# A change to a kernel

A Trainium2 kernel in raw Bass. Each change is traced through the code before it is run; then its result is given, and at the end why.

## The inputs

From the reference program:

~~~python
kernel_name = 'mk_xattn_ffn_d2_seqx_r4_0bff32'
~~~

The reference program's inputs, by name, type and shape:

~~~text
x: float32 [8, 512, 256]
ctx_2048: float32 [8, 1024, 512]
mask_BxS2_ik0: int32 [8, 1024]
L0_xattn_Wq: float32 [256, 1024]
L0_xattn_Wkv: float32 [512, 2048]
L0_xattn_null_kv: float32 [2, 64]
L0_xattn_Wout: float32 [1024, 256]
L0_xattn_ln_scale: float32 [256]
L0_xattn_ln_bias: float32 [256]
L0_ffn_w_gate: float32 [1024, 256]
L0_ffn_w_up: float32 [1024, 256]
L0_ffn_w_down: float32 [256, 1024]
L1_xattn_b: float32 [1]
L1_ffn_w1: float32 [256, 1024]
L1_ffn_b1: float32 [1024]
L1_ffn_w2: float32 [1024, 256]
L1_ffn_b2: float32 [256]
~~~

## The kernel

This version passes the check below. Parts that the changes do not touch are left out, as marked.

~~~python
from contextlib import ExitStack
import numpy as np
import concourse.bass as bass
from concourse import mybir
from concourse.alu_op_type import AluOpType as ALU
F32 = mybir.dt.float32
F32R = mybir.dt.float32r
BF16 = mybir.dt.bfloat16
I32 = mybir.dt.int32
ACT = mybir.ActivationFunctionType
AX_X = mybir.AxisListType.X
P = 128
D = 256
DC = D // P
S = 512
QT = S // P
M = 1024
MT = M // P
C = 512
CC = C // P
SLOT = 1024
HALF = S // 2
def identity(nc, pool, ident, sem):
    nc.gpsimd.memset(ident[:, :], 0.0).then_inc(sem, 1)
    pool.wait_ge(sem, 1)
    nc.gpsimd.affine_select(out=ident[:, :], in_=ident[:, :], compare_op=ALU.not_equal, fill=1.0,
                            base=0, pattern=[[-1, P]], channel_multiplier=1).then_inc(sem, 1)
def alone(eng):
    eng.nop(nofuse=True)
def cross_attention_16(nc, batches, x, ctx, Wq, Wkv, null_kv, Wout, ln_scale, ln_bias, x1):
    HEADS, DH = 16, 64
    INNER = HEADS * DH
    PAIRS = HEADS // 2
# ... lines 34 to 44 stand in the diff
    assert PER_QUAD % 2 == 0 and PER_BATCH % 2 == 0
    class At:
        def __init__(self, b, q, odd, last_quad, final):
            self.b, self.q, self.odd, self.final = b, q, odd, final
            self.last_quad, self.last = last_quad, last_quad and odd == 1
            self.more = not (self.last and final)
            self.par = odd
            self.names = ((LAST if self.more else FINAL) if self.last else ODD) if odd else EVEN
        def even(self):
            return At(self.b, self.q, 0, self.last_quad, self.final)
        def next_quad(self):
            return (0 if self.last_quad else self.q + 1), self.b * QUADS + (self.q + 1)
        def slot(self, name):
# ... lines 58 to 67 stand in the diff
            return self.b * (PAIRS * STEPS) + self.q * (2 * STEPS) + (self.odd * STEPS + s)
        def half(self, h):
            return self.b * (PAIRS * 2) + self.q * 4 + (2 * self.odd + h)
        def bank0(self, s):
            return self.b * BANK0 + self.q * (2 * STEPS + 4) + (self.odd * (STEPS + 2) + s + 1)
        def bank0_norm(self, h):
            return self.b * BANK0 + self.q * (2 * STEPS + 4) + (self.odd * (STEPS + 2) + STEPS + 1 + h)
    def odd_offset(odd):
        return len(EVEN) if odd else 0
    def head_slot(name):
        n = HEAD.index(name)
        return n % 2, n // 2
    def all_pairs(eng, body):
        def quad(b, q, last_quad, final):
            body(At(b, q, 0, last_quad, final))
            body(At(b, q, 1, last_quad, final))
        def batch(b, first, final):
            if first:
                quad(b, 0, False, final)
            with eng.Fori(1 if first else 0, QUADS - 1) as q:
                quad(b, q, False, final)
            quad(b, QUADS - 1, True, final)
        batch(0, True, False)
        if batches > 2:
            with eng.Fori(1, batches - 1) as b:
                batch(b, False, False)
        batch(batches - 1, False, True)
    with ExitStack() as es:
# ... lines 96 to 111 left out
        ctx_in = [sb(f"ctx_in{i}", [P, 2, C]) for i in range(2)]
        cT = [sb(f"cT{i}", [P, CC, M], F32R) for i in "hl"]
        x_in, xn = sb("x_in", [P, QT, D]), sb("xn", [P, QT, D])
        xT = [sb(f"xT{i}", [P, DC, S], F32R) for i in "hl"]
        stats, mv, rstd = ([sb(f"{n}{i}", [P, QT, w]) for i in "xy"] for n, w in (("stats", 6), ("mv", 2), ("rstd", 1)))
        k_raw, q_raw = sb("k_raw", [P, M]), sb("q_raw", [P, 2, S])
        kst = [[sb(f"kst{i}{e}", [P, M], F32R) for e in range(2)] for i in range(2)]
        qs = [[sb(f"qs{i}{w}", [P, 2, S], F32R) for w in "hl"] for i in range(2)]
# ... lines 120 to 131 left out
        oT = sb("oT", [P, PAIRS, S])
# ... lines 133 to 135 left out
        slot = [es.enter_context(nc.psum_tensor(f"a_slot{i}", [P, SLOT], F32)) for i in range(2)]
# ... lines 137 to 143 left out
        slot_full, slot_free = [sem(f"slot_full{i}") for i in range(2)], [sem(f"slot_free{i}") for i in range(2)]
        tb_full, tb_free = [sem(f"tb_full{i}") for i in range(2)], [sem(f"tb_free{i}") for i in range(2)]
# ... lines 146 to 162 left out
        def _(sp):
# ... lines 164 to 171 left out
            def load_context(b, g):
                if not (isinstance(b, int) and b == 0 and g < 2):
# ... lines 174 to 186 left out
            def residual(b):
                if not (isinstance(b, int) and b == 0):
# ... lines 189 to 200 left out
            def body(at):
                if not (at.last_quad and at.final):
                    nq, quad = at.next_quad()
                    if at.last_quad and not at.odd:
# ... lines 205 to 208 left out
                    load_kq(at.pair(2), nq * (2 * P) + at.odd * P)
                    if not at.odd:
# ... lines 211 to 221 left out
        def _(pool):
# ... lines 223 to 243 left out
            def split_kq(pair, par, k_slot, q_slot):
                pool.wait_ge(slot_free[k_slot[0]], k_slot[1] + 1)
                alone(pool)
                for e in range(2):
                    nc.gpsimd.tensor_scalar(kst[par][e][:, :], k_raw[:, :], 1.0, 0.0, ALU.mult, ALU.add
                                            ).then_inc(k_hi, 1)
                pool.wait_ge(slot_free[q_slot[0]], q_slot[1] + 1)
                alone(pool)
                split(q_raw[:, :, :], [t[:, :, :] for t in qs[par]], q_split, pair * 2)
# ... lines 253 to 270 left out
            split_kq(0, 0, head_slot("K1'"), head_slot("Q'"))
            split_weights_kq(1)
            def body(at):
                if at.last and at.more:
                    root(0, at.b + 1)
                if at.more:
                    split_kq(at.pair(1), 1 - at.par, at.slot("K1'"), at.slot("Q'"))
                if not (at.last_quad and at.final):
                    split_weights_kq(at.pair(2))
                    if not at.odd:
                        i, n = at.slot("V1")
# ... lines 282 to 288 left out
        def _(pe):
            def acquire(where):
                i, n = where
                pe.wait_ge(slot_free[i], n)
# ... lines 293 to 319 left out
            def queries(where, pair):
                pe.wait_ge(wq_split, pair * 2 + 2)
                out = acquire(where)
                for e in range(2):
                    for c in range(DC):
                        both = [w[:, c * 2 + e, :, :].rearrange("p r d -> p (r d)") for w in wq]
                        mm = three(out[:, e * S:(e + 1) * S], both, [t[:, c, :] for t in xT], c == 0, c == DC - 1)
                mm.then_inc(slot_full[where[0]], 1)
            def values(where, quad, i):
                if i == 0:
                    pe.wait_ge(wv_split, quad * 2 + 2)
                out = acquire(where)
                for t in range(4):
                    m = (4 * i + t) * P
                    for c in range(CC):
                        mm = three(out[:, t * 256:(t + 1) * 256], [a[:, c, m:m + P] for a in cT],
                                   [w[:, c, :] for w in wv], c == 0, c == CC - 1)
                mm.then_inc(slot_full[where[0]], 1)
            def null_scores(where, b):
                pe.wait_ge(slot_free[where[0]], where[1] + 1)
# ... lines 340 to 342 left out
                        mm = three(tb[0][:, t * HEADS:(t + 1) * HEADS], [a[:, c, t * P:(t + 1) * P] for a in xT],
                                   [w[:, c, :] for w in wn], c == 0, c == DC - 1)
                mm.then_inc(tb_full[0], 1)
            def scores(where, pair, par, s):
                t, e = s // 2, s % 2
                if s == 0:
                    pe.wait_ge(k_lo, pair * 2 + 2)
                    pe.wait_ge(q_split, pair * 2 + 2)
                out = acquire(where)
                for n in range(2):
                    for w in range(2):
                        mm = nc.tensor.matmul(out[:, n * 512:(n + 1) * 512], qs[par][w][:, e, t * P:(t + 1) * P],
                                              kst[par][e][:, n * 512:(n + 1) * 512], start=(w == 0), stop=(w == 1))
                mm.then_inc(slot_full[where[0]], 1)
            def transposes(at, s):
                i, n = at.score_slot(s)
                pe.wait_ge(slot_free[i], n + 1)
                for k in range(2):
                    pe.wait_ge(tb_free[k], at.bank0(s) if k == 0 else at.step(s))
                    for j in range(4):
                        m = (4 * k + j) * P
                        mm = nc.tensor.transpose(tb[k][:, j * P:(j + 1) * P], p[s % 2][:, m:m + P], ident[:, :])
                    mm.then_inc(tb_full[k], 1)
            def weighted_values(at, h, quarter):
# ... lines 367 to 378 stand in the diff
                        mm = nc.tensor.matmul(pv[h][e * DH:(e + 1) * DH, 0:HALF], v[:, k, col:col + DH], pt[h][:, e, k, :],
                                              start=(k == 0), stop=(k == MT - 1))
                if quarter == 3:
                    mm.then_inc(pv_done, 1)
            def spread_norms(at, h):
                pe.wait_ge(r_done, at.half(h) * 3 + 3)
                pe.wait_ge(tb_free[0], at.bank0_norm(h))
                out = tb[0][:, :].rearrange("p (w q) -> p w q", w=2)
                for w in range(2):
                    for t in range(2):
                        src = rmat[:, h, w, 2 * t:2 * t + 2, :].rearrange("p e d -> p (e d)")
                        mm = nc.tensor.transpose(out[:, w, t * P:(t + 1) * P], src, ident[:, :])
                mm.then_inc(tb_full[0], 1)
            def output(at):
                where = at.slot("OUT")
                out = acquire(where)
                pe.wait_ge(norm_done, at.half(2))
                for t in range(QT):
                    for j in range(PAIRS):
                        mm = nc.tensor.matmul(out[:, t * D:(t + 1) * D], oT[:, j, t * P:(t + 1) * P], wout[:, j, :],
                                              start=(j == 0), stop=(j == PAIRS - 1))
                mm.then_inc(slot_full[where[0]], 1)
            pe.wait_ge(ident_done, 2)
            for g in range(4):
                context_slot(head_slot(f"C{g}"), 0, g)
            x_slot(head_slot("X"), 0)
            for n in range(2):
                keys(head_slot(f"K{n}'"), 0, n)
            queries(head_slot("Q'"), 0)
# ... lines 408 to 419 stand in the diff
                        if s == 4:
# ... lines 421 to 450 stand in the diff
            def filled(where):
                i, n = where
                act.wait_ge(slot_full[i], n + 1)
                return slot[i]
            def copy_k(where, pair, n):
                src = filled(where)
                if n == 0:
                    act.wait_ge(k_lo, pair * 2)
                    act.wait_ge(k_hi, pair * 2)
                nc.scalar.copy(k_raw[:, n * 512:(n + 1) * 512], src[:, 0:512]).then_inc(slot_free[where[0]], 1)
            def copy_q(where, pair):
                src = filled(where)
                act.wait_ge(q_split, pair * 2)
                nc.scalar.copy(q_raw[:, :, :], src[:, :].rearrange("p (e m) -> p e m", e=2)
# ... lines 465 to 470 stand in the diff
            def store_turned(at, s):
                act.wait_ge(tb_full[0], at.bank0(s) + 1)
                h, t, e = s // 4, (s // 2) % 2, s % 2
                nc.scalar.copy(pt[h][:, e, 0:4, t * P:(t + 1) * P],
                               tb[0][:, :].rearrange("p (k q) -> p k q", k=4)).then_inc(tb_free[0], 1)
            def null_exponent(at, h):
                act.wait_ge(z_done, at.half(h) + 1)
                nc.scalar.activation(p0[:, 4 * h:4 * h + 4], zb[:, 4 * h:4 * h + 4], ACT.Exp).then_inc(p0_done, 1)
            def copy_norm(at, h):
                act.wait_ge(tb_full[0], at.bank0_norm(h) + 1)
                act.wait_ge(norm_done, at.half(h))
                nc.scalar.copy(rb[:, :, :], tb[0][:, :].rearrange("p (w q) -> p w q", w=2)).then_inc(tb_free[0], 1)
            def copy_hi(where, dst, c):
                src = filled(where)[:, :].rearrange("p (c m) -> p c m", c=c)
                nc.scalar.copy(dst, src).then_inc(hi_done, 1)
            for g in range(4):
                copy_hi(head_slot(f"C{g}"), cT[0][:, :, g * 256:(g + 1) * 256], CC)
            copy_hi(head_slot("X"), xT[0][:, :, :], DC)
            for n in range(2):
                copy_k(head_slot(f"K{n}'"), 0, n)
            copy_q(head_slot("Q'"), 0)
            exponent(head_slot("S0'"), 0, 0)
# ... lines 493 to 500 stand in the diff
                        if s == 4:
# ... lines 502 to 531 stand in the diff
                    if at.more:
                        exponent(at.slot("S0'"), at.step(8), 0)
            all_pairs(act, body)
        @block.vector
        def _(dve):
            def filled(where):
                i, n = where
                dve.wait_ge(slot_full[i], n + 1)
                return slot[i]
            def maximum(where, step, s, par):
                src = filled(where)
                nc.vector.tensor_reduce(negmax[:, s:s + 1], src[:, :], AX_X, ALU.max, negate=True
                                        ).then_inc(max_done, 1)
                dve.wait_ge(max_done, step + 1)
                nc.vector.tensor_scalar(bias[:, s:s + 1], negmax[:, s:s + 1], SCALE, neg_null[par][:, s:s + 1],
                                        ALU.mult, ALU.min).then_inc(bias_done, 1)
            def store_turned(at, s):
                dve.wait_ge(tb_full[1], at.step(s) + 1)
                h, t, e = s // 4, (s // 2) % 2, s % 2
                nc.vector.tensor_copy(pt[h][:, e, 4:8, t * P:(t + 1) * P],
                                      tb[1][:, :].rearrange("p (k q) -> p k q", k=4)).then_inc(tb_free[1], 1)
            def key_lo(pair, par, e):
                dve.wait_ge(k_hi, pair * 2 + e + 1)
                own, other = slice(e * DH, (e + 1) * DH), slice((1 - e) * DH, (2 - e) * DH)
                nc.vector.tensor_tensor(kst[par][e][other, :], k_raw[own, :], kst[par][e][own, :].bitcast(F32),
                                        ALU.subtract).then_inc(k_lo, 1)
            def null_scores(b):
                fills = b * BANK0
                dve.wait_ge(tb_full[0], fills + 1)
# ... lines 561 to 563 left out
            def null_of_pair(pair_in_batch, pair, par):
                nc.vector.tensor_copy(neg_null[par][:, :].rearrange("p (t e) -> p t e", e=2),
                                      null_all[:, :, bass.ds(pair_in_batch * 2, 2)]).then_inc(null_ready, 1)
                dve.wait_ge(null_ready, pair + 1)
            def null_shift(at, h):
                c = slice(4 * h, 4 * h + 4)
                dve.wait_ge(bias_done, at.step(4 * h + 3) + 1)
                nc.vector.tensor_tensor(zb[:, c], bias[:, c], neg_null[at.par][:, c], ALU.subtract).then_inc(z_done, 1)
            def denominators(at, h):
# ... lines 573 to 575 left out
                i, k = at.score_slot(4 * h + 3)
                dve.wait_ge(slot_free[i], k + 1)
# ... lines 578 to 587 left out
            def normalise(at, h):
                n = at.half(h)
                dve.wait_ge(pv_done, n + 1)
                dve.wait_ge(tb_free[0], at.bank0_norm(h) + 1)
                nc.vector.tensor_tensor(tmp[:, :], pv[h][:, 0:HALF], rb[:, 0, :], ALU.mult).then_inc(tmp_done, 1)
                dve.wait_ge(tmp_done, n + 1)
                dst = oT[:, :, h * HALF:(h + 1) * HALF]
                dst = dst[:, at.q * 2 + at.odd, :] if isinstance(at.q, int) else \
                    dst[:, bass.ds(at.q * 2 + at.odd, 1), :].rearrange("p o n -> p (o n)")
                nc.vector.scalar_tensor_tensor(out=dst, in0=rb[:, 1, :], scalar=null_v[:, 0:1], in1=tmp[:, :],
                                               op0=ALU.mult, op1=ALU.add).then_inc(norm_done, 1)
# ... lines 599 to 611 left out
            def normalise_x(b):
                dve.wait_ge(rstd_done[0], b * 2 + 2)
                if not (isinstance(b, int) and b <= 1):
# ... lines 615 to 619 left out
            def write_lo(where, b, g):
                parts = [t[:, :, g * 256:(g + 1) * 256] for t in cT] if g < 4 else [t[:, :, :] for t in xT]
                src = filled(where)[:, :].rearrange("p (c m) -> p c m", c=CC if g < 4 else DC)
                dve.wait_ge(hi_done, b * 5 + (g + 1))
                nc.vector.tensor_tensor(parts[1], src, parts[0].bitcast(F32), ALU.subtract
                                        ).then_inc(slot_free[where[0]], 1)
            def normalise_y(at):
                i, n = at.slot("OUT")
                dve.wait_ge(slot_free[i], n + 1)
                statistics(1, [yn[:, t, :] for t in range(QT)], 1e-6, at.b)
                dve.wait_ge(rstd_done[1], at.b * 2 + 2)
                for t in range(QT):
                    ins = nc.vector.tensor_scalar(yn[:, t, :], yn[:, t, :], mv[1][:, t, 0:1], rstd[1][:, t, :],
                                                  ALU.subtract, ALU.mult)
                ins.then_inc(yn_done, 1)
            dve.wait_ge(const_loaded, 7 * 16)
            nc.vector.tensor_tensor(wq_null.rearrange("p c (h d) -> p (c h) d", h=HEADS),
                                    wq_all.rearrange("p c (h d) -> p (c h) d", h=HEADS),
                                    null_k[:, :].unsqueeze(1).to_broadcast([P, DC * HEADS, DH]), ALU.mult
                                    ).then_inc(null_done, 1)
            dve.wait_ge(null_done, 1)
            nc.vector.tensor_reduce(wn_raw[:, :, :].rearrange("p c h -> p (c h)"),
                                    wq_null.rearrange("p c (h d) -> p (c h) d", h=HEADS), AX_X, ALU.add
                                    ).then_inc(null_done, 1)
            dve.wait_ge(null_done, 2)
            nc.vector.tensor_copy(wn[0][:, :, :], wn_raw[:, :, :]).then_inc(null_done, 1)
            dve.wait_ge(null_done, 3)
            nc.vector.tensor_tensor(wn[1][:, :, :], wn_raw[:, :, :], wn[0][:, :, :].bitcast(F32), ALU.subtract
                                    ).then_inc(null_done, 1)
            x_statistics(0)
            normalise_x(0)
            for g in range(5):
                write_lo(head_slot(f"C{g}" if g < 4 else "X"), 0, g)
            for e in range(2):
# ... lines 654 to 678 stand in the diff
                            null_of_pair(at.q * 2 + (at.odd + 1), nxt, 1 - at.par)
                    if s == 5:
                        denominators(at, 0)
                    if s == 6:
# ... lines 683 to 701 stand in the diff
    F = 1024
    FC = F // P
    ROUND = 1.5 * 2.0 ** 23
    TAIL = 3
    with ExitStack() as es:
        def sb(name, shape, dt=F32):
            return es.enter_context(nc.sbuf_tensor("b_" + name, shape, dt))
        def sem(name):
            return es.enter_context(nc.semaphore("b_" + name))
        ident, identb, ones = sb("ident", [P, P]), sb("identb", [P, P], BF16), sb("ones", [P, P])
        raw = [sb(f"raw{i}", [P, 2048]) for i in range(3)]
        wsum, wmean, wscale = sb("wsum", [P, 3]), sb("wmean", [P, 3]), sb("wscale", [P, 3])
        wq = [sb(f"wq{i}", [P, 2048], BF16) for i in range(3)]
        wT = [sb(f"wT{i}", [P, 2048], BF16) for i in range(3)]
        x_in = [sb(f"x_in{i}", [P, QT, D]) for i in range(2)]
        xn, xr = sb("xn", [P, QT, D]), sb("xr", [P, QT, D])
        xq, xqT = sb("xq", [P, QT, D], BF16), sb("xqT", [P, QT, D], BF16)
        stats, mv, rstd, half = sb("stats", [P, QT, 6]), sb("mv", [P, QT, 2]), sb("rstd", [P, QT, 1]), sb("half", [P, QT, 1])
        xmax, xinv, xs = sb("xmax", [P, QT]), sb("xinv", [P, QT]), sb("xs", [P, QT])
        gscale, uscale = sb("gscale", [P, QT]), sb("uscale", [P, QT])
        sg = [sb(f"sg{i}", [P, F]) for i in range(2)]
        h = [sb(f"h{i}", [P, F]) for i in range(2)]
        hs = [sb(f"hs{i}", [P, F]) for i in range(2)]
        hq = [sb(f"hq{i}", [P, F], BF16) for i in range(2)]
        hqT = [sb(f"hqT{i}", [P, F], BF16) for i in range(2)]
# ... lines 727 to 831 left out
        def _(act):
            for i, (rows, cols) in enumerate(BLOCKS):
                for part in range(2):
                    act.wait_ge(wT_full, 2 * i + part + 1)
                    nc.scalar.copy(wT[i][:, part * F:(part + 1) * F], hT[:, :]).then_inc(wT_done, 1)
            with act.Fori(0, batches // 2) as k:
                for i in range(2):
                    b = k * 2 + i
                    act.wait_ge(xT_full, b + 1)
                    nc.scalar.copy(xqT[:, :, :].rearrange("p t d -> p (t d)"), xT[:, :]).then_inc(xqT_done, 1)
                    for n in range(QT + 2):
# ... lines 843 to 851 left out
                        if n >= 2:
                            m = n - 2
                            act.wait_ge(hT_full, b * QT + (m + 1))
                            nc.scalar.copy(hqT[m % 2][:, :], hT[:, :]).then_inc(hqT_done, 1)
# ... lines 856 to 955 left out
def cross_attention_8(nc, batches, x2, ctx, mask, b_logit, x3):
    HEADS, DH = 8, 32
    GH = 4
    GROUPS = HEADS // GH
    GD = GH * DH
    STEPS = QT * GH
    US = STEPS // 2
    AHEAD = 2
    OPEN = ["K0'", "K1'", "K2'", "K3'", "Q0'", "Q1'", "S0'", "S1'"]
    EXTRA = {5: "K0'", 7: "K1'", 9: "K2'", 11: "K3'", 12: "Q0'", 13: "Q1'"}
    FILLS = []
    for s in range(STEPS):
        FILLS += [f"S{s + AHEAD}" if s + AHEAD < STEPS else f"S{s + AHEAD - STEPS}'"]
        FILLS += [EXTRA[s]] if s in EXTRA else []
    FINAL = [f"S{s}" for s in range(AHEAD, STEPS)]
    assert len(OPEN) % 2 == 0 and len(FILLS) % 2 == 0
    BIG = 3e38
    class Group:
        def __init__(self, b, g, first, last):
# ... lines 975 to 979 left out
            self.fills = FINAL if self.last else FILLS
        def slot(self, name):
            n = len(OPEN) + self.fills.index(name)
            return n % 2, self.index * (len(FILLS) // 2) + n // 2
        def score_slot(self, s):
            if s >= STEPS:
                return self.slot(f"S{s - STEPS}'")
            if s >= AHEAD:
                return self.slot(f"S{s}")
            n = len(OPEN) - AHEAD + s
            return n % 2, self.index * (len(FILLS) // 2) + n // 2
        def step(self, s):
            return self.index * STEPS + s
# ... lines 993 to 1017 left out
    def wait(eng, semaphore, value):
        if not isinstance(value, int) or value > 0:
            eng.wait_ge(semaphore, value)
    with ExitStack() as es:
# ... lines 1022 to 1035 left out
        qT = [sb(f"qT{g}", [P, GH, S], F32R) for g in range(GROUPS)]
# ... lines 1037 to 1042 left out
        slot = [es.enter_context(nc.psum_tensor(f"c_slot{i}", [P, SLOT], F32)) for i in range(2)]
# ... lines 1044 to 1047 left out
        slot_full, slot_free = [sem(f"slot_full{i}") for i in range(2)], [sem(f"slot_free{i}") for i in range(2)]
        tb_full, tb_free = [sem(f"tb_full{i}") for i in range(2)], [sem(f"tb_free{i}") for i in range(2)]
# ... lines 1050 to 1152 left out
        def _(pe):
            def acquire(where):
                wait(pe, slot_free[where[0]], where[1])
# ... lines 1156 to 1173 left out
            def scores(where, g, s, operands=()):
                for i, n in operands:
                    pe.wait_ge(slot_free[i], n + 1)
                out = acquire(where)
                t, e = s // GH, s % GH
                for n in range(2):
                    mm = nc.tensor.matmul(out[:, n * 512:(n + 1) * 512], qT[g][:, e, t * P:(t + 1) * P],
                                          kT[g][:, e, n * 512:(n + 1) * 512], start=True, stop=True)
                mm.then_inc(slot_full[where[0]], 1)
            def transposes(gr, s):
                pe.wait_ge(exp_done, gr.step(s) + 1)
                for k in range(2):
                    wait(pe, tb_free[k], gr.step(s))
                    for j in range(4):
                        m = (4 * k + j) * P
                        mm = nc.tensor.transpose(tb[k][:, j * P:(j + 1) * P], p[s % 2][:, m:m + P], ident[:, :])
                    mm.then_inc(tb_full[k], 1)
            def weighted_values(b, g, h, unit, k):
                if k == 0:
                    for i in range(2):
                        pe.wait_ge(tb_free[i], unit * US + US)
                    pe.wait_ge(v_loaded[g], b * 16 + 16)
                    wait(pe, scaled, unit - 1)
                for e in range(GH):
                    mm = nc.tensor.matmul(pv[h][e * DH:(e + 1) * DH, 0, :], v[g][:, k, e * DH:(e + 1) * DH],
                                          pt[h][:, e, k, :], start=(k == 0), stop=(k == MT - 1))
                if k == MT - 1:
                    mm.then_inc(pv_done, 1)
# ... lines 1202 to 1209 left out
            for two in range(2):
                turn_queries(open_slot(f"Q{two}'"), 0, two)
            scores(open_slot("S0'"), 0, 0, [open_slot(n) for n in OPEN[:-AHEAD]])
            scores(open_slot("S1'"), 0, 1)
            def body(gr):
                for s in range(STEPS):
                    h = s // US
                    if s + AHEAD < STEPS:
                        scores(gr.score_slot(s + AHEAD), gr.g, s + AHEAD)
                    elif not gr.last:
                        operands = [gr.slot(n) for n in EXTRA.values()] if s + AHEAD == STEPS else []
                        scores(gr.score_slot(s + AHEAD), gr.next_g, s + AHEAD - STEPS, operands)
# ... lines 1222 to 1225 left out
                    if gr.unit_before(h):
                        weighted_values(*gr.unit_before(h), s % US)
# ... lines 1228 to 1233 left out
            for k in range(MT):
                weighted_values(end.b, end.g, 1, end.unit(1), k)
            turn_back(end.b, end.g, 1, end.unit(1))
        @block.scalar
        def _(act):
            def copy_out(where, dst, n):
                act.wait_ge(slot_full[where[0]], where[1] + 1)
                nc.scalar.copy(dst, slot[where[0]][:, 0:n].bitcast(F32R)).then_inc(slot_free[where[0]], 1)
            def exponent(where, index, g, s):
                act.wait_ge(slot_free[where[0]], where[1] + 1)
                wait(act, tb_full[1], index * STEPS + (s - 1))
                if s % US == 0:
                    wait(act, rden_done, index * 2 + (s // US - 3))
                nc.scalar.activation(p[s % 2][:, :], masked[s % 2][:, :], ACT.Exp, bias=shift[:, s % 4:s % 4 + 1],
                                     scale=-1.0, accum_out=dsum[:, g, s // GH, s % GH:s % GH + 1]
                                     ).then_inc(exp_done, 1)
            def store_turned(gr, s):
                act.wait_ge(tb_full[0], gr.step(s) + 1)
                t = (s // GH) % 2
                nc.scalar.copy(pt[s // US][:, s % GH, 0:4, t * P:(t + 1) * P],
                               tb[0][:, :].rearrange("p (k q) -> p k q", k=4)).then_inc(tb_free[0], 1)
            def copy_sums(b, g, h, unit):
                act.wait_ge(pv_done, unit + 1)
                wait(act, pv_turned, unit)
                nc.scalar.copy(pvs[:, :], pv[h][:, 0, :]).then_inc(pv_copied, 1)
            def copy_operand(where, name, g):
# ... lines 1260 to 1262 left out
                else:
                    copy_out(where, qT[g][:, 2 * n:2 * n + 2, :].rearrange("p e q -> p (e q)"), 2 * S)
            for name in OPEN[:-AHEAD]:
                copy_operand(open_slot(name), name, 0)
            exponent(open_slot("S0'"), 0, 0, 0)
            def body(gr):
                for s in range(STEPS):
                    if s + 1 < STEPS:
                        exponent(gr.score_slot(s + 1), gr.index, gr.g, s + 1)
                    elif not gr.last:
                        exponent(gr.score_slot(s + 1), gr.index + 1, gr.next_g, 0)
# ... lines 1274 to 1277 left out
                    store_turned(gr, s)
# ... lines 1279 to 1283 left out
        def _(dve):
# ... lines 1285 to 1311 left out
            def minimum(where, index, s):
                dve.wait_ge(slot_full[where[0]], where[1] + 1)
                wait(dve, exp_done, index * STEPS + (s - 1))
                alone(dve)
                nc.vector.tensor_tensor_reduce(masked[s % 2][:, :], slot[where[0]][:, :], penalty[:, :], 1.0, BIG,
                                               ALU.add, ALU.min, shift[:, s % 4:s % 4 + 1]
                                               ).then_inc(slot_free[where[0]], 1)
            def store_turned(gr, s):
                dve.wait_ge(tb_full[1], gr.step(s) + 1)
                t = (s // GH) % 2
                nc.vector.tensor_copy(pt[s // US][:, s % GH, 4:8, t * P:(t + 1) * P],
                                      tb[1][:, :].rearrange("p (k q) -> p k q", k=4)).then_inc(tb_free[1], 1)
# ... lines 1324 to 1344 left out
            minimum(open_slot("S0'"), 0, 0)
            minimum(open_slot("S1'"), 0, 1)
            def body(gr):
                for s in range(STEPS):
                    if s + AHEAD < STEPS:
                        minimum(gr.score_slot(s + AHEAD), gr.index, s + AHEAD)
                    elif not gr.last:
                        if s + AHEAD == STEPS and gr.next_g == 0:
                            i, n = gr.score_slot(STEPS - 1)
                            dve.wait_ge(slot_free[i], n + 1)
                            make_penalty(gr.next_b)
                        minimum(gr.score_slot(s + AHEAD), gr.index + 1, s + AHEAD - STEPS)
                    store_turned(gr, s)
# ... lines 1358 to 1368 left out
def gelu_ffn(nc, batches, x3, w1, b1, w2, b2, out):
# ... lines 1370 to 1377 left out
    with ExitStack() as es:
# ... lines 1379 to 1390 left out
        xT = [sb(f"xT{i}", [P, DC, S], F32R) for i in "hl"]
        h = [sb(f"h{i}", [P, S]) for i in range(2)]
        hs = [sb(f"hs{i}", [P, FC, S], F32R) for i in "hl"]
        x_psum = es.enter_context(nc.psum_tensor("d_px", [P, DC * S], F32))
        h_psum = [es.enter_context(nc.psum_tensor(f"d_ph{i}", [P, S], F32)) for i in range(2)]
        y_psum = [es.enter_context(nc.psum_tensor(f"d_py{i}", [P, S], F32)) for i in range(2)]
# ... lines 1397 to 1497 left out
        def _(act):
            def x_high(b):
                act.wait_ge(x_turned, b + 1)
                nc.scalar.copy(xT[0][:, :, :], x_psum[:, :].rearrange("p (c m) -> p c m", c=DC)).then_inc(x_hi, 1)
# ... lines 1502 to 1514 left out
        def _(dve):
# ... lines 1516 to 1525 left out
            def normalise(b, i):
                dve.wait_ge(rstd_done, b + 1)
                for t in range(QT):
                    ins = nc.vector.tensor_scalar(xn[:, t, :], x_in[i][:, t, :], mv[:, t, 0:1], rstd[:, t, :],
                                                  ALU.subtract, ALU.mult)
                ins.then_inc(xn_done, 1)
# ... lines 1532 to 1536 left out
            normalise(0, 0)
# ... lines 1538 to 1542 left out
            def body(k, i, last, final):
                b = k * 2 + i
                for m in range(FC):
# ... lines 1546 to 1548 left out
                    if not last:
                        if m == 0:
                            statistics(b + 1, 1 - i, k + (i + 1))
                        if m == 3:
                            normalise(b + 1, 1 - i)
# ... lines 1554 to 1563 left out
def two_layers(nc, batches, x, ctx, mask, Wq, Wkv, null_kv, Wout, ln_scale, ln_bias, w_gate, w_up, w_down,
               b_logit, w1, b1, w2, b2, out):
    x1, x2, x3 = (nc.dram_tensor(n, (batches, S, D), F32, kind="Internal").ap() for n in ("x1", "x2", "x3"))
# ... lines 1567 to 1586 left out
~~~

## The check

Each version is built for the chip and then run in the instruction-level simulator with its race detector on. The run must end, and the outputs must be finite and agree with the reference within bounds. A version can fail by a data race, a semaphore race, a deadlock, NaN or inf, wrong values, a read of memory that it has not written, or a refusal by the build. The simulator fills memory that was never written with NaN and refuses most reads of bytes that still belong to an earlier tile.

## Change 1, to the kernel above

~~~diff
--- before.py
+++ after.py
@@ -34,11 +34,11 @@
     QUADS = PAIRS // 2
     STEPS = 8
     SCALE = DH ** -0.5
-    EVEN = ["S1", "K0'", "S2", "K1'", "S3", "Q'", "S4", "V0", "V1", "S5", "S6", "S7", "S0'"]
-    ODD = ["S1", "K0'", "S2", "K1'", "S3", "Q'", "S4", "S5", "S6", "S7", "S0'"]
-    LAST = ["S1", "C0", "S2", "C1", "S3", "C2", "S4", "C3", "S5", "X", "S6", "K0'", "S7", "K1'", "Q'", "OUT", "S0'"]
-    FINAL = [n for n in LAST if n[0] == "S" and n != "S0'"] + ["OUT"]
-    HEAD = ["C0", "C1", "C2", "C3", "X", "K0'", "K1'", "Q'", "S0'"]
+    EVEN = ["S2", "K0'", "S3", "K1'", "S4", "Q'", "S5", "V0", "S6", "V1", "S7", "S0'", "S1'"]
+    ODD = ["S2", "K0'", "S3", "K1'", "S4", "Q'", "S5", "S6", "S7", "S0'", "S1'"]
+    LAST = ["S2", "C0", "S3", "C1", "S4", "C2", "S5", "C3", "S6", "X", "S7", "K0'", "K1'", "Q'", "OUT", "S0'", "S1'"]
+    FINAL = [n for n in LAST if n[0] == "S" and n[-1] != "'"] + ["OUT"]
+    HEAD = ["C0", "C1", "C2", "C3", "X", "K0'", "K1'", "Q'", "S0'", "S1'"]
     BANK0 = PAIRS * (STEPS + 2) + 1
     PER_QUAD = len(EVEN) + len(ODD)
     PER_BATCH = (QUADS - 1) * PER_QUAD + len(EVEN) + len(LAST)
@@ -58,10 +58,12 @@
             n = len(HEAD) + odd_offset(self.odd) + self.names.index(name)
             return n % 2, self.b * (PER_BATCH // 2) + self.q * (PER_QUAD // 2) + n // 2
         def score_slot(self, s):
-            if s in (0, 8):
-                n = len(HEAD) + odd_offset(self.odd) - 1 + (len(self.names) if s == 8 else 0)
-                return n % 2, self.b * (PER_BATCH // 2) + self.q * (PER_QUAD // 2) + n // 2
-            return self.slot(f"S{s}")
+            if 2 <= s < 8:
+                return self.slot(f"S{s}")
+            if s >= 8:
+                return self.slot(f"S{s - 8}'")
+            n = len(HEAD) + odd_offset(self.odd) - 2 + s
+            return n % 2, self.b * (PER_BATCH // 2) + self.q * (PER_QUAD // 2) + n // 2
         def pair(self, plus=0):
             return self.b * PAIRS + self.q * 2 + (self.odd + plus)
         def step(self, s):
@@ -367,12 +369,10 @@
                 if quarter == 0:
                     pe.wait_ge(tb_free[0], at.bank0(4 * h + 3) + 1)
                     pe.wait_ge(tb_free[1], at.step(4 * h + 3) + 1)
-                    if h == 0:
-                        at_even = at.even()
-                        for name in ("V0", "V1"):
-                            i, n = at_even.slot(name)
-                            pe.wait_ge(slot_free[i], n + 1)
                     pe.wait_ge(norm_done, at.half(0))
+                if h == 0 and quarter in (0, 2):
+                    i, n = at.even().slot(f"V{quarter // 2}")
+                    pe.wait_ge(slot_free[i], n + 1)
                 for k in range(2 * quarter, 2 * quarter + 2):
                     for e in range(2):
                         col = at.odd * P + e * DH
@@ -408,12 +408,18 @@
             pe.wait_ge(const_loaded, 7 * 16)
             pe.wait_ge(null_done, 4)
             null_scores(head_slot("X"), 0)
-            scores(head_slot("S0'"), 0, 0, 0)
+            for s in range(2):
+                scores(head_slot(f"S{s}'"), 0, 0, s)
             def body(at):
                 nxt = at.pair(1)
                 for s in range(STEPS):
-                    if s < 7:
-                        scores(at.slot(f"S{s + 1}"), None, at.par, s + 1)
+                    if s < 6:
+                        scores(at.slot(f"S{s + 2}"), None, at.par, s + 2)
+                    elif not at.last:
+                        scores(at.slot(f"S{s - 6}'"), nxt, 1 - at.par, s - 6)
+                    transposes(at, s)
+                    if s >= 4:
+                        weighted_values(at, 0, s - 4)
                     if at.last and at.more:
                         if s < 4:
                             context_slot(at.slot(f"C{s}"), at.b + 1, s)
@@ -421,30 +427,26 @@
                             x_slot(at.slot("X"), at.b + 1)
                         if s in (5, 6):
                             keys(at.slot(f"K{s - 5}'"), nxt, s - 5)
+                        if s == 7:
+                            queries(at.slot("Q'"), nxt)
                     elif at.more:
                         if s < 2:
                             keys(at.slot(f"K{s}'"), nxt, s)
                         if s == 2:
                             queries(at.slot("Q'"), nxt)
-                    if s >= 4:
-                        weighted_values(at, 0, s - 4)
-                    transposes(at, s)
-                    if s == 7 and not at.last:
-                        scores(at.slot("S0'"), nxt, 1 - at.par, 0)
-                    if s == 3 and not at.odd:
-                        for i in range(2):
-                            values(at.slot(f"V{i}"), at.b * QUADS + at.q, i)
+                    if s in (3, 4) and not at.odd:
+                        values(at.slot(f"V{s - 3}"), at.b * QUADS + at.q, s - 3)
                 spread_norms(at, 0)
                 for quarter in range(4):
                     weighted_values(at, 1, quarter)
                 spread_norms(at, 1)
                 if at.last:
                     if at.more:
-                        queries(at.slot("Q'"), nxt)
                         null_scores(at.slot("X"), at.b + 1)
                     output(at)
                     if at.more:
-                        scores(at.slot("S0'"), nxt, 1 - at.par, 0)
+                        for s in range(2):
+                            scores(at.slot(f"S{s}'"), nxt, 1 - at.par, s)
             all_pairs(pe, body)
         @block.scalar
         def _(act):
@@ -465,6 +467,8 @@
                                ).then_inc(slot_free[where[0]], 1)
             def exponent(where, step, s):
                 act.wait_ge(bias_done, step + 1)
+                if not (isinstance(step, int) and step <= 1):
+                    act.wait_ge(tb_full[1], step - 1)
                 src = filled(where)
                 nc.scalar.activation(p[s % 2][:, :], src[:, :], ACT.Exp, bias=bias[:, s:s + 1], scale=SCALE,
                                      accum_out=dsum[:, s:s + 1]).then_inc(slot_free[where[0]], 1)
@@ -493,8 +497,9 @@
             def body(at):
                 nxt = at.pair(1)
                 for s in range(STEPS):
-                    if s < 7:
-                        exponent(at.slot(f"S{s + 1}"), at.step(s + 1), s + 1)
+                    if s < 7 or not at.last:
+                        exponent(at.score_slot(s + 1), at.step(s + 1), (s + 1) % STEPS)
+                    store_turned(at, s)
                     if at.last and at.more:
                         if s < 4:
                             copy_hi(at.slot(f"C{s}"), cT[0][:, :, s * 256:(s + 1) * 256], CC)
@@ -502,30 +507,25 @@
                             copy_hi(at.slot("X"), xT[0][:, :, :], DC)
                         if s in (5, 6):
                             copy_k(at.slot(f"K{s - 5}'"), nxt, s - 5)
+                        if s == 7:
+                            copy_q(at.slot("Q'"), nxt)
                     elif at.more:
                         if s < 2:
                             copy_k(at.slot(f"K{s}'"), nxt, s)
                         if s == 2:
                             copy_q(at.slot("Q'"), nxt)
-                    store_turned(at, s)
-                    if s == 7:
-                        copy_norm(at, 0)
-                        if not at.last:
-                            exponent(at.slot("S0'"), at.step(8), 0)
-                    if s == 3 and not at.odd:
-                        for i in range(2):
-                            where = at.slot(f"V{i}")
-                            nc.scalar.copy(v[:, 4 * i:4 * i + 4, :],
-                                           filled(where)[:, :].rearrange("p (t n) -> p t n", t=4)
-                                           ).then_inc(slot_free[where[0]], 1)
+                    if s in (3, 4) and not at.odd:
+                        where = at.slot(f"V{s - 3}")
+                        nc.scalar.copy(v[:, 4 * (s - 3):4 * (s - 2), :],
+                                       filled(where)[:, :].rearrange("p (t n) -> p t n", t=4)
+                                       ).then_inc(slot_free[where[0]], 1)
                     if s == 4:
                         null_exponent(at, 0)
                     if s == 6:
                         null_exponent(at, 1)
-                copy_norm(at, 1)
+                for h in range(2):
+                    copy_norm(at, h)
                 if at.last:
-                    if at.more:
-                        copy_q(at.slot("Q'"), nxt)
                     where = at.slot("OUT")
                     nc.scalar.copy(yn[:, :, :], filled(where)[:, :].rearrange("p (t d) -> p t d", t=QT)
                                    ).then_inc(slot_free[where[0]], 1)
@@ -654,25 +654,25 @@
                 key_lo(0, 0, e)
             null_scores(0)
             null_of_pair(0, 0, 0)
-            maximum(head_slot("S0'"), 0, 0, 0)
+            for s in range(2):
+                maximum(head_slot(f"S{s}'"), s, s, 0)
             def body(at):
                 nxt = at.pair(1)
                 for s in range(STEPS):
-                    if s < 7:
-                        maximum(at.slot(f"S{s + 1}"), at.step(s + 1), s + 1, at.par)
-                    if at.last and at.more:
-                        if s < 4:
-                            write_lo(at.slot(f"C{s}"), at.b + 1, s)
-                        if s == 4:
-                            write_lo(at.slot("X"), at.b + 1, 4)
+                    if s < 6:
+                        maximum(at.slot(f"S{s + 2}"), at.step(s + 2), s + 2, at.par)
+                    elif not at.last:
+                        maximum(at.slot(f"S{s - 6}'"), at.step(s + 2), s - 6, 1 - at.par)
                     store_turned(at, s)
                     if at.last and at.more:
+                        if s < 5:
+                            write_lo(at.slot(f"C{s}" if s < 4 else "X"), at.b + 1, s)
                         if s == 0:
                             x_statistics(at.b + 1)
                         if s == 2:
                             normalise_x(at.b + 1)
-                    if s in (4, 5) and not at.last:
-                        key_lo(nxt, 1 - at.par, s - 4)
+                    if s in (3, 4) and not at.last:
+                        key_lo(nxt, 1 - at.par, s - 3)
                     if s == 3:
                         null_shift(at, 0)
                         if not at.last:
@@ -683,19 +683,18 @@
                         repeat_norms(at, 0)
                         null_shift(at, 1)
                     if s == 7:
-                        if not at.last:
-                            maximum(at.slot("S0'"), at.step(8), 0, 1 - at.par)
                         denominators(at, 1)
                         repeat_norms(at, 1)
-                        normalise(at, 0)
-                normalise(at, 1)
+                for h in range(2):
+                    normalise(at, h)
                 if at.last:
                     if at.more:
                         for e in range(2):
                             key_lo(nxt, 1 - at.par, e)
                         null_scores(at.b + 1)
                         null_of_pair(0, nxt, 1 - at.par)
-                        maximum(at.slot("S0'"), at.step(8), 0, 1 - at.par)
+                        for s in range(2):
+                            maximum(at.slot(f"S{s}'"), at.step(8 + s), s, 1 - at.par)
                     normalise_y(at)
             all_pairs(dve, body)
 def ternary_ffn(nc, batches, x1, w_gate, w_up, w_down, x2):
~~~

### Trace

1. Hunks in order:
   - Fill lists EVEN, ODD, LAST, FINAL and HEAD: scores run two steps ahead, and V0, V1 and Q' move.
   - `score_slot`: formulas for s of 0, 1, 8 and 9.
   - `weighted_values`: the V waits are split per quarter.
   - PE head and body: order of `scores`, `transposes`, `values`, `queries`.
   - `exponent`: a new wait on `tb_full[1]`.
   - ACT body: `store_turned`, `copy_q`, V copies and `copy_norm` move.
   - DVE: `maximum` two ahead, `write_lo` after `store_turned`, `key_lo` at s=3,4, both `normalise` calls after the loop.
   - No buffer changes size.

2. Does slot arithmetic hold? HEAD=10, EVEN=13, ODD=11, LAST=17. PER_QUAD=24 and PER_BATCH=3*24+30=102, both even. Even `score_slot(1)` gives n=9: slot 1, index 4, which is the head's S1'. For q=1 it gives 12+4=16; the preceding ODD S1' has n=10+13+10=33, 33//2=16. Odd: 10+13-2+1=22 equals EVEN's S1' (10+12). New batch: LAST's S1' has n=39, so 19+36=55, and 51+4=55. All agree.

3. Does PE fill in list order?
   - Even: S2,K0'; S3,K1'; S4,Q'; S5,V0; S6,V1; S7; S0'; S1'.
   - Odd drops V0 and V1.
   - LAST: S2,C0; S3,C1; S4,C2; S5,C3; S6,X; S7,K0'; K1'; Q'; then OUT,S0',S1'.
   - FINAL: S2 to S7, OUT.

   Each matches its list.

4. Can `p[s % 2]` be overwritten while PE still reads it? `act.wait_ge(tb_full[1], step - 1)` with step 10 asks for 9 fills, so transposes of step 8 are complete. `tb_full[1]` is incremented by the last transpose of k=1, behind k=0, and the Trainium skill's TensorE page says matmuls complete in program order. Steps 0 and 1 have no earlier reader. This wait closes it.

5. Does a cycle arise in an even body? S0 sits in slot 0, S1 in slot 1.
   - PE s=0: S2 needs S0 freed (earlier exponent); K0' needs S1 freed (ACT s=0, whose bias already exists).
   - PE s=1: S3 needs S2 freed at ACT s=1, which needs DVE s=0's maximum and transposes(0); both precede.
   - PE s=4: S6 needs exponent S5 at ACT s=4. ACT s=3 first copies V0, which PE issued at the end of its s=3.
   - PE s=6: S0' takes slot 1 after V1's copy at ACT s=4, and waits on `k_lo` from DVE s=3,4 and on `q_split` from Pool after Q' at s=2.
   - PE s=7: S1' takes slot 0 after S7, freed at ACT s=6. That exponent needs transposes(5), already issued.
   - ACT s=7: exponent S0' needs transposes(6), from PE s=6.

   No edge points forward.

6. Odd body: S6 and S0' use slot 0, S5, S7 and S1' slot 1. S7 at PE s=5 needs S5 freed at ACT s=4; S0' needs S6 freed at ACT s=5; S1' needs S7 freed at ACT s=6. Each precedes.

7. LAST: from n=23, scores S2 to S7 use slot 1 and C0 to X slot 0. C1 needs C0 freed by `write_lo` at DVE s=0, after `hi_done` from ACT s=0. Then K0' slot 0, K1' 1, Q' 0, OUT 1, S0' 0, S1' 1. K1' at PE s=6 needs exponent S7 at ACT s=6, which precedes ACT's `copy_k` of K1'. S1' needs OUT copied by ACT before its S0' exponent; DVE reaches `normalise_y` only afterwards, and ACT does not need it. No cycle.

8. Does the earlier `queries` in LAST read an unfinished `xT`? Q' acquires slot 0 after every earlier slot-0 fill is freed. X is in slot 0 and is freed by `write_lo`, which waited on `hi_done`; both halves are therefore written. K0' likewise follows C0 to C3.

9. Does h=0 read unfilled `v`? Quarter 0 touches k=0,1 after V0's free; quarter 2 touches k=4,5 after V1's. ACT's V1 copy at s=4 writes `v[:, 4:8]`, disjoint from the first two quarters. h=1 follows both waits. Old readers of `v` precede the V fills on PE.

10. Removed block: `copy_norm(at, 0)` formerly stood before exponent S0', and carried an ordering after `denominators(at, 0)`. Can exponent S0' overwrite `dsum` column 0 early? It waits on `bias_done` for step 8, made at DVE s=6, after `denominators` at s=5 in a strict FIFO queue. Columns 4 to 7 are next written by the following pair's S4, whose bias follows DVE s=7. Reads inside lines 573 to 587 are left out, but the call places are printed.

11. `bias` and `neg_null`: S0' rewrites `bias[:, 0]` only after PE filled S0', behind transposes(0), which waited for exponent S0's free. `null_shift(at, 0)` read it on DVE at s=3. S0' and S1' use `1 - at.par`, written by `null_of_pair` at s=3, with its wait. `step(s + 2)` gives 8 and 9 at s=6,7, so `max_done` and `bias_done` stay in sequence.

12. tb[0] count: `bank0_norm(0)` is 9, one null fill and eight transposes; spread 1 is 10; the next pair starts at 11. PE still does spreads after s=7. `copy_norm(1)` needs `normalise(0)`, which needs `copy_norm(0)`; the chain ends. PV reuse waits `norm_done >= half(0)`.

13. `kst[1-par]`: Pool writes after K1' is freed, so after PE's earlier scores. `k_raw` reuse waits for `k_lo` and `k_hi`; `key_lo` merely moves one step earlier and still waits on `k_hi`. In the left-out lines, the SP loads and Pool weight splits cannot be checked.

14. Weighing: no printed line leaves a hazard. The riskiest access is the exponent into `p`, closed by the `tb_full[1]` wait; next is `dsum` column 0, closed by `bias_done`. A residual risk lies in unseen SP and Pool lines. The forecast is a pass.

Verdict before the run: it passes the check (chance of passing: 86 in 100).

### Result

The version passed the check.

## Why change 1 passed

A near version failed with a data race:

~~~text
RaceCondition: Single-core race (core 0)
WRITE(a_probs1) without proper synchronization with prior op READ(a_probs1) which is PE instruction #313, but this WRITE is only synchronized with PE instructions through #312.
Prior Instruction I-1327 :  PE Matmult wait:S[a_tb_free1]>=5 out=[dt.float32@a_tb1_set:[[512, 128], [1, 128]]] in=[dt.float32@a_ident_set:[[128, 128], [1, 128]], dt.float32@a_probs1_set+512:[[1024, 128], [1, 128]]] start_tensor_calc=True stop_tensor_calc=True is_transpose=True tile_size=(128, 128) tile_position=(0, 0) 
[cut]
~~~

From that version to this one:

~~~diff
--- before.py
+++ after.py
@@ -468,4 +468,6 @@
             def exponent(where, step, s):
                 act.wait_ge(bias_done, step + 1)
+                if not (isinstance(step, int) and step <= 1):
+                    act.wait_ge(tb_full[1], step - 1)
                 src = filled(where)
                 nc.scalar.activation(p[s % 2][:, :], src[:, :], ACT.Exp, bias=bias[:, s:s + 1], scale=SCALE,
~~~

The easiest place to break was the reuse of `p[s % 2]`. In the passing kernel PE issued `scores` for S{s+2} after `transposes(at, s)`, so `filled(where)` in `exponent` also proved that the transposes had read `p`. Change 1 puts `scores(at.slot(f"S{s + 2}"), ...)` before `transposes(at, s)`, so `slot_full` no longer proves it.

The near version lacked only `act.wait_ge(tb_full[1], step - 1)`. Its message names a PE transpose with `a_tb_free1]>=5` and offset 512 in `a_probs1`. By `pe.wait_ge(tb_free[k], ...)` and `m = (4 * k + j) * P`, that is step 5, k=1, j=0, reading `p[1]`. The writer is not named; it is likely the exponent of step 7. Before it, ACT had run `store_turned(at, 5)`, whose wait on `tb_full[0]` covers only the k=0 transposes. That fits synchronization through #312 but not #313.

With the line, step 7 waits for `tb_full[1] >= 6`. The sixth increment sits on the last k=1 transpose of step 5, and the Trainium skill's TensorE page says matmuls start and complete in program order, so all eight reads are done. The code and the message decide the case, with that page's rule. The pass shows nothing about the chip.

The trace in hindsight. The forecast was right. Step 4 decided it: step 10 does wait for 9 fills, covering steps 0 to 8, and steps 0 and 1 have no earlier reader. It found the wait that the near version lacked, but did not say that putting `scores` before `transposes` made the wait necessary. The recounts hold: 10, 13, 11 and 17 names, PER_QUAD 24, PER_BATCH 102, and both joins at 16 and 55. Step 13's open doubt about SP loads and Pool weight splits is settled for the simulator by the pass. Step 10 on `denominators`, step 8 on `keys`, and step 7's "ACT does not need it" rested partly on left-out lines.

To carry over. When a producer's matmuls are moved ahead of the transposes that read a double buffer, check whether the full-slot wait still implied those reads were done, and whether a wait on the last of the split reads, here `tb_full[1]` rather than `tb_full[0]`, replaces it.
